# A change to a kernel

A Trainium2 kernel in raw Bass. Each change is traced through the code before it is run; then its result is given, and at the end why.

## The kernel

This version passes the check below. Parts that the changes do not touch are left out, as marked.

~~~python
from contextlib import ExitStack
import concourse.bass as bass
from concourse import mybir
F32 = mybir.dt.float32
F32R = mybir.dt.float32r
I32 = mybir.dt.int32
I16 = mybir.dt.int16
ALU = mybir.AluOpType
ACT = mybir.ActivationFunctionType
AX_X = mybir.AxisListType.X
P = 128
EPS = 1e-5
class Pos:
    def __init__(self, k, i=None, step=0):
        self.k, self.i, self.step = k, i, step
    def __add__(self, n):
        return Pos(self.k + n, self.i, self.step)
    def times(self, a, b=0):
        c = a * self.k + b
        return c if self.i is None else self.i * (a * self.step) + c
    def div(self, n):
        assert self.step % n == 0
        return Pos(self.k // n, self.i, self.step // n)
    def mod(self, n):
        assert self.step % n == 0
        return self.k % n
def wait(eng, sem, value):
    if not isinstance(value, int) or value > 0:
        eng.wait_ge(sem, value)
def gnn_moe_kernel(nc, x, src, dst, etype, basis, att, gate_w, root, bias,
                   moe_gate_wT, moe_gate_b, w1T, sb1, rb1, w2T, sb2, rb2, out):
    N, H = x.shape
# ... lines 33 to 39 left out
    NT = N // P + 1
    TAIL = N - P
    NG = NT // 2
    assert N % P and NT == 2 * NG + 1 and NT % 8 == 7
    PW = 2 * P
    NPAIR = (E + R * (PW - 1)) // PW
    ET = 2 * NPAIR
    assert NPAIR % 2 == 1
    ER, EC = 125, E // 125
    ISUB = 120 // NB
    BP = NB * ISUB
# ... lines 51 to 63 stand in the diff
    src_rows = nc.dram_tensor("src_rows", (ET, P), I16, kind="Internal").ap()
    w_dram = [nc.dram_tensor(f"w_dram{l}", (R * ISUB, P, H), F32, kind="Internal").ap() for l in range(2)]
    ctx = ExitStack()
    with ctx:
        base = nc.sbuf_base + (-nc.sbuf_base) % 64
        top = [base]
        def place(name, shape, dt=F32, at=None):
# ... lines 71 to 73 left out
            if at is None:
# ... lines 75 to 80 left out
        ones_lower = sb("ones_lower", [P, PW])
        ones, lower = ones_lower[:, 0:P], ones_lower[:, P:PW]
        before = sb("before", [P, P])
        gatew = [sb(f"gatew{l}", [P, R, H]) for l in range(2)]
        bias_b = [sb(f"bias_b{l}", [P, H]) for l in range(2)]
# ... lines 86 to 89 left out
        dst_slot = sb("dst_slot", [P, ET], I32)
        src_slot = sb("src_slot", [P, ET])
        src_row16 = sb("src_row16", [ET, P], I16)
        scat_slot = sb("scat_slot", [P, ET], I32)
        dups = sb("dups", [P, ET])
        trash_f = sb("trash_f", [P, ET])
        keep = sb("keep", [P, ET])
# ... lines 97 to 120 left out
        fill_rec = sb("fill_rec", [P, ET, 2], I32)
        zeros = sb("zeros", [P, H])
# ... lines 123 to 142 left out
        assert a6 <= a4 and e3 <= a3 <= e4
        late = max(e4, a4)
        top[0] = late
# ... lines 146 to 149 left out
        row_src = sb("row_src", [P, ET * P], I16)
        stage0, s1 = place("stage0", [P, KC, H], at=m_at)
        assert s1 <= top[0]
        xy_at = top[0]
        xin = sb("xin", [P, 4, 2, H])
        yout = sb("yout", [P, 2, 2, H])
        stage_w1, s3 = place("stage_w1", [P, KC, FH], at=xy_at)
        stage_w2, s4 = place("stage_w2", [P, FC, H], at=s3)
        assert s4 <= top[0]
# ... lines 159 to 162 left out
        xn_e = sb("xn_e", [P, 4, H])
        eh, el = sb("eh", [P, 2, H], F32R), sb("el", [P, 2, H], F32R)
        same = sb("same", [P, 2, 2, PW], F32R)
        msg = sb("msg", [P, 4, H])
        stage1, s2 = place("stage1", [P, KC, H], at=xe_at)
        assert s2 <= top[0]
        scratch = sb("scratch", [P, H])
        assert top[0] <= nc.sbuf_usable_end, (top[0], nc.sbuf_usable_end)
        th, tl = (th_a, th_b), (tl_a, tl_b)
        top[0] = late
        xr = sb("xr", [P, 2, QT, H])
        assert top[0] <= root2_end
# ... lines 175 to 194 left out
        pr = sb("pr", [P, QT, NE])
# ... lines 196 to 201 left out
        assert top[0] <= nc.sbuf_usable_end, (top[0], nc.sbuf_usable_end)
        bank = [ctx.enter_context(nc.psum_tensor(f"bank{i}", [P, 512], F32)) for i in range(8)]
        tpb, outb, wb, cnt = bank[0:2], bank[2:4], bank[4:6], bank[6]
        downb = [*wb, *tpb]
        def sem(name):
            return ctx.enter_context(nc.semaphore(name))
# ... lines 208 to 213 left out
        s_zero_rows = sem("trash_rows_zeroed")
# ... lines 215 to 231 left out
        s_norm = sem("tile_normalised")
        s_tp = sem("transposed")
        s_hi = sem("hi_written")
        s_lo = sem("lo_written")
        s_mm = sem("product_done")
# ... lines 237 to 242 stand in the diff
        s_gate = sem("gate_logit")
        s_sig = sem("gate_value")
        s_eh = sem("gated_hi")
        s_el = sem("gated_lo")
        s_scat = [sem(f"scattered{j}") for j in range(2)]
# ... lines 248 to 256 left out
        s_rs = sem("pair_rstd")
# ... lines 258 to 293 left out
        s_dn = sem("down_done")
        s_oe = sem("out_written")
        s_ost = [sem(f"out_stored{i}") for i in range(4)]
        def wait_apart(eng, sem, value):
            wait(eng, sem, value)
# ... lines 299 to 312 stand in the diff
                self.layer = LAYER[phase]
                self.T = t + START[phase]
                self.n = t + NODES_BEFORE[phase]
                self.g = t.div(2)
                self.gg = t.div(2) + (NG + 1) * self.layer
        class Pair:
            def __init__(self, phase, u):
                self.phase, self.u = phase, u
                self.layer = LAYER[phase]
                self.T = START[phase] + 2 * u
                self.U = PAIRS_BEFORE[phase] + u
                self.e = 2 * self.U
                self.two = 2 * (self.U % 2)
                self.own = 1 - u % 2
        def scattered(eng, layer):
            for j in range(2):
                eng.wait_ge(s_scat[j], 16 * NPAIR * (layer + 1))
        def pair_at(phase, u):
            return Pair(phase, u) if 0 <= u < NPAIR else None
        def later(st, ahead):
            if st.t.i is not None:
                return Step(st.phase, st.t + ahead)
# ... lines 335 to 342 stand in the diff
            for t in range(8):
                step(Step(phase, Pos(t)))
# ... lines 345 to 352 stand in the diff
            return st.t.div(2) + CS * st.layer
        def pair_rows(table, g, tiles):
            if tiles == 1:
                return table[TAIL:N, :].rearrange("(p j) d -> p j d", j=1)
            pairs = table[0:2 * P * NG, :].rearrange("(g p j) d -> g p j d", p=P, j=2)
# ... lines 358 to 363 stand in the diff
            for q in range(4):
                group(Pos(q))
            with eng.Fori(1, NQ // 4 - 1) as i:
                for k in range(4):
                    group(Pos(k, i, 4))
            for q in range(NQ - 4, NQ):
                group(Pos(q))
        def tiles_of(q):
            return QLAST if q.i is None and q.k == NQ - 1 else QT
        def missing(q):
            return q.i is None and q.k >= NQ
        block = ctx.enter_context(nc.Block())
        @block.sync
        def _(sp):
            def load_pair(phase, g):
                gg = g + (NG + 1) * LAYER[phase]
                tiles = 1 if g.i is None and g.k == NG else 2
                table = x if phase == SA else y1
                sp.dma_start(xin[:, gg.mod(4), 0:tiles, :], pair_rows(table, g, tiles)).then_inc(s_xin[gg.mod(4)], 16)
            def load_basis(layer, c):
                rows = basis[layer].rearrange("b (s i) o -> (b s) i o", s=ISUB)
                sl = slice(4 * c.k, 4 * c.k + 4) if c.i is None else bass.ds(c.times(4), 4)
                cg = c + CS * layer
                for q in (slice(0, BMAIN), slice(BMAIN, BP)):
                    sp.dma_start(basis_t[q, cg.mod(2), :, :], rows[q, sl, :]).then_inc(s_bin[cg.mod(2)], 16)
            def store_w(layer, u):
                ug = u + CS // 2 * layer
                wait(sp, s_wv, ug.times(2, 2))
                rows = w_dram[layer].rearrange("m (u c j) o -> u j m c o", c=2, j=4)
                for j in range(4):
                    if u.i is None:
                        dst_rows = rows[u.k, j]
                    else:
                        dst_rows = rows[bass.ds(u.times(1), 1), j].rearrange("u m c o -> m (u c) o")
                    sp.dma_start(dst_rows, wevac[32 * j:32 * j + R * ISUB, ug.mod(2), :, :]).then_inc(s_wst[ug.mod(2)], 16)
# ... lines 399 to 411 stand in the diff
                        else:
                            wait(sp, s_tp, st.T.times(1, 2))
                        load_pair(st.phase, st.g + 4)
                    if (st.t.i is not None or st.t.k > 1):
                        store_pair(st.phase, st.g + (-1))
                if c is not None:
                    if st.t.i is not None or st.t.k < 2 * CS - 4:
                        wait(sp, s_w, c.times(1, 1))
                        load_basis(st.layer, st.t.div(2) + 2)
                    if st.t.mod(4) == 3:
                        store_w(st.layer, st.t.div(4))
                if st.t.i is None and st.t.k in (2 * CS - 3, 2 * CS + 1):
                    first, last = (0, EARLY) if st.t.k < 2 * CS else (EARLY, CS)
                    for i in range(2):
                        sp.wait_ge(s_wst[i], 64 * (CS // 4 * st.layer + last // 4))
                    if st.layer:
                        sp.wait_ge(s_mm, C0)
                    rows = slice(4 * first, 4 * last)
                    sp.dma_start(wrl[rows, :, :].bitcast(F32),
                                 w_dram[st.layer].rearrange("m i o -> i m o")[rows]).then_inc(s_wl, 16)
            def store_pair(phase, g):
                gg = g + (NG + 1) * LAYER[phase]
                tiles = 1 if g.i is None and g.k == NG else 2
                n = g.times(2, tiles + NODES_BEFORE[phase])
# ... lines 436 to 451 stand in the diff
                sp.dma_start(t[:], a.rearrange("(p c) -> p c", p=ER)).then_inc(s_edges, 16)
            load_pair(SA, Pos(0))
            sp.dma_start(stage0[:], root[0].rearrange("(k p) o -> p k o", p=P)).then_inc(s_root[0], 16)
            for l in range(2):
                sp.dma_start(bias_b[l][:], bias[l].rearrange("(a d) -> a d", a=1).to_broadcast([P, H])).then_inc(s_small, 16)
                for s in range(R):
                    sp.dma_start(gatew[l][:, s, :], gate_w[l][s].rearrange("d a -> a d").to_broadcast([P, H])).then_inc(s_small, 16)
            for g in range(1, 4):
                load_pair(SA, Pos(g))
            for c in range(2):
                load_basis(0, Pos(c))
# ... lines 463 to 471 stand in the diff
            for c in range(1, FC):
                sp.dma_start(b1[:, c:c + 1], rb1[2 * c - 2:2 * c, :].rearrange("e (f a) -> (e f) a", a=1)).then_inc(s_sm2, 16)
            for i in range(3):
                sp.dma_start(b2[i * NR2:i * NR2 + NE, :], rb2).then_inc(s_sm2, 16)
                sp.dma_start(b2[i * NR2 + NE:(i + 1) * NR2, :], sb2).then_inc(s_sm2, 16)
            walk(sp, SA, step)
            flush_stores(SA)
            for c in range(2):
                load_basis(1, Pos(c))
            walk(sp, SC, step)
            flush_stores(SC)
            load_experts()
            def q_rows(table, q):
                if q.i is None and q.k == NQ - 1:
                    return table[N - QLAST * P:N, :].rearrange("(p j) d -> p j d", j=QLAST)
                groups = table[0:QT * P * (NQ - 1), :].rearrange("(q p j) d -> q p j d", p=P, j=QT)
                if q.i is None:
                    return groups[q.k]
                return groups[bass.ds(q.times(1), 1)].rearrange("q p j d -> p (q j) d")
            def q_tiles(q):
                return QLAST if q.i is None and q.k == NQ - 1 else QT
            def load_group(q):
                if q.i is None and q.k >= NQ:
# ... lines 495 to 497 left out
            def load_z(q):
                n = q_tiles(q)
                wait(sp, s_ost[q.mod(4)], q.div(4).times(16))
# ... lines 501 to 517 left out
            def group(q):
                if q.i is not None or q.k > 0:
# ... lines 520 to 526 left out
        def _(pool):
            pool.memset(ident[:], 0.0).then_inc(s_pool, 1)
            pool.memset(ones[:], 1.0).then_inc(s_pool, 1)
            pool.memset(zeros[:], 0.0).then_inc(s_pool, 1)
# ... lines 531 to 570 left out
            def rstd_of(r, m, mean, var, key, index, done):
                n = r.shape[-1]
                pool.tensor_scalar(r, var, EPS, None, ALU.add).then_inc(key, 1)
# ... lines 574 to 579 left out
            def pair_rstd(g):
                s, n = g.mod(4), 1 if g.i is None and g.k == NG else 2
                wait_apart(pool, s_ag, g.times(2, n))
                rstd_of(rstd[:, s, 0:n], nmr[:, s, 0:n], mv[:, s, 0:n, 0], mv[:, s, 0:n, 1], s_rs,
                        g, s_stat)
            for g in range(4):
                pair_rstd(Pos(g))
# ... lines 587 to 589 left out
            for g in range(4, pairs_done):
                pair_rstd(Pos(g))
# ... lines 592 to 595 left out
            pair_rstd(Pos(pairs_done))
# ... lines 597 to 599 left out
            pair_rstd(Pos(pairs_done + 1))
# ... lines 601 to 603 left out
            turn_g = TURN_AT // 2 + 3
            for g in range(pairs_done + 2, turn_g):
                pair_rstd(Pos(g))
            pool.wait_ge(s_row16, 1)
            pool.dma_start(src_rows, src_row16[:]).then_inc(s_srow, 16)
            pair_rstd(Pos(turn_g))
# ... lines 610 to 612 left out
            pool.dma_start(row_src[:],
                           src_rows.rearrange("(a t) p -> a (t p)", a=1).to_broadcast([P, ET * P])).then_inc(s_srcb, 16)
            def gather(pr):
                for e, t in ((pr.e, 2 * pr.u), (pr.e + 1, 2 * pr.u + 1)):
                    wait(pool, s_xn, e - 5)
                    pool.indirect_dma_start(out=gx[:, e % 6, :], out_offset=None, in_=x if pr.phase == SB else y1,
                                            in_offset=bass.IndirectOffsetOnAxis(ap=dst_slot[:, t:t + 1], axis=0))\
                        .then_inc(s_gx[e % 6], 16)
            def scatter(pr):
# ... lines 622 to 630 stand in the diff
                    pool.wait_ge(s_msg, e + 1)
                    pool.indirect_dma_start(out=y1 if pr.phase == SB else z,
                                            out_offset=bass.IndirectOffsetOnAxis(ap=scat_slot[:, t:t + 1], axis=0),
                                            in_=msg[:, e % 4, :], in_offset=None, compute_op=ALU.add)\
                        .then_inc(s_scat[e % 2], 16)
# ... lines 636 to 639 left out
            def ahead(phase, u):
                a4, a5 = pair_at(phase, u + 4), pair_at(phase, u + 5)
                if a5 and a5.u > 2:
                    gather(a5)
                if phase == SB and a4:
                    edge_root(a4)
            def edges(phase):
                for u in range(NPAIR):
                    if u:
# ... lines 649 to 664 stand in the diff
                ahead(SD, u)
            edges(SD)
            scattered(pool, 1)
            def group(q):
                if not missing(q + 3):
# ... lines 670 to 677 left out
            def add_x(q):
                n = tiles_of(q)
                wait(pool, s_zin[q.mod(4)], q.div(4).times(16, 16))
                wait(pool, s_xr[q.mod(2)], q.div(2).times(16, 16))
                zq = zr[:, q.mod(4), 0:n, :]
                pool.tensor_tensor(zq, zq, xr[:, q.mod(2), 0:n, :], ALU.add).then_inc(s_zx, 1)
# ... lines 684 to 688 left out
            walk_groups(pool, group)
        @block.scalar
        def _(act):
            act.wait_ge(s_root[0], 16)
            act.activation(root1h[:], stage0[:], ACT.Copy).then_inc(s_rooth, 1)
# ... lines 694 to 700 stand in the diff
                wait(act, s_tp, st.T.times(1, 1))
                wait(act, s_mm, st.T.times(1, -1))
                s = st.T.mod(2)
                f = ACT.Relu if st.phase == SC else ACT.Copy
                act.activation(th_a[:, s, :], tpb[s][:], f).then_inc(s_hi, 1)
            def edge_hi(pr):
                for b in range(2):
                    wait(act, s_tp, pr.T + b + 1)
                    wait(act, s_mm, pr.T - 2)
                    act.activation(th[pr.own][:, b, :], tpb[(pr.T + b) % 2][:], ACT.Copy).then_inc(s_hi, 1)
            def edge_xn(pr):
                for e in (pr.e, pr.e + 1):
                    s = e % 4
                    wait(act, s_el, e - 3)
                    if pr.phase == SB:
                        wait(act, s_est, pr.U + 1)
                        act.activation(xn_e[:, s, :], gx[:, e % 6, :], ACT.Identity, bias=enmr[:, s, :],
# ... lines 718 to 723 stand in the diff
                wait(act, s_gate, pr.e + 2)
                act.activation(gate[:, s:s + 2], logit[:, s:s + 2], ACT.Sigmoid).then_inc(s_sig, 1)
                wait(act, s_sig, pr.U + 1)
                if pr.u:
                    wait(act, s_tp, pr.T)
                for j in range(2):
                    act.activation(eh[:, j, :], xn_e[:, s + j, :], ACT.Copy, scale=gate[:, s + j:s + j + 1]).then_inc(s_eh, 1)
            def message(pr, j):
                e = pr.e + j
                wait(act, s_mm, pr.T + j + 1)
                wait(act, s_scat[j], 16 * (pr.U - 1))
                act.activation(msg[:, e % 4, :], outb[(pr.T + j) % 2][:], ACT.Copy).then_inc(s_msg, 1)
            def w_evac(c):
                u = c.div(2)
                wait(act, s_w, c.times(1, 1))
                if c.mod(2) == 0:
                    wait(act, s_wst[u.mod(2)], u.div(2).times(64))
                act.activation(wevac[:, u.mod(2), c.mod(2), :], wb[c.mod(2)][:], ACT.Copy).then_inc(s_wv, 1)
            def w_hi(layer, m):
                act.wait_ge(s_wl, 32 * (layer + 1))
# ... lines 744 to 752 left out
            def pair_step(phase, u):
                a1, a2, a3 = (pair_at(phase, u + n) for n in (1, 2, 3))
                if u > 0:
                    message(Pair(phase, u - 1), 1)
# ... lines 757 to 762 left out
                if u >= 0:
                    message(Pair(phase, u), 0)
                if phase == SD and u >= NPAIR - 5:
                    n = 2 * (u - (NPAIR - 5))
                    expert_hi(n)
                    expert_hi(n + 1)
            def step(st):
                a1, a2 = later(st, 1), later(st, 2)
                lead = lead_in(st)
                if a1:
# ... lines 773 to 778 stand in the diff
                if st.t.i is None:
                    if st.phase == SA and st.t.k == 1:
                        act.wait_ge(s_root[1], 16)
                        act.activation(root2h[:], stage1[:], ACT.Copy).then_inc(s_rooth, 1)
                    if W_SPLIT_AT <= st.t.k < W_SPLIT_AT + R * ISUB // 2:
                        for m in range(2):
                            w_hi(st.layer, 2 * (st.t.k - W_SPLIT_AT) + m)
                if lead:
                    pair_step(*lead)
            norm(Step(SA, Pos(0)))
            norm(Step(SA, Pos(1)))
            hi(Step(SA, Pos(0)))
# ... lines 791 to 797 stand in the diff
                pair_step(SD, u)
            message(Pair(SD, NPAIR - 1), 1)
            scattered(act, 1)
            def q_norm(q):
                n = tiles_of(q)
# ... lines 803 to 814 left out
            def gelu(q, c):
# ... lines 816 to 819 left out
                act.activation(gel[:, u % 2, 0:n], outb[u % 2][:, 0:n], ACT.Gelu,
# ... lines 821 to 869 left out
        def _(pe):
            def product(out_ap, hi_t, lo_t, hi_m, lo_m, ks, start=True, stop=True):
                ks = list(ks)
                for k in ks:
                    for a, b in ((hi_t, hi_m), (lo_t, hi_m), (hi_t, lo_m)):
                        first = start and k == ks[0] and a is hi_t and b is hi_m
                        last = stop and k == ks[-1] and b is lo_m
                        ins = pe.matmul(out_ap, a(k), b(k), start=first, stop=last)
                return ins
            pe.wait_ge(s_const, 1)
            pe.wait_ge(s_cnt, 1)
            pe.matmul(cnt[0:ER, 0:1], before[0:ER, 0:ER], e_scan[:, EC - 1:EC], start=True, stop=True)
            pe.matmul(cnt[:, 1:2], ones[0:ER, :], e_scan[:, EC - 1:EC], start=True, stop=True).then_inc(s_cnt, 1)
# ... lines 883 to 889 stand in the diff
                    if st.t.mod(2) == 0:
                        wait(pe, s_xin[st.gg.mod(4)], st.gg.div(4).times(16, 16))
                    source = xin[:, st.gg.mod(4), st.t.mod(2), :]
                for k in range(KC):
                    ins = pe.transpose(tpb[s][:, k * P:(k + 1) * P], source[:, k * P:(k + 1) * P], ident[:])
                ins.then_inc(s_tp, 1)
            def edge_turn(pr):
                wait(pe, s_same, 2 * pr.U + 2)
                wait(pe, s_el, pr.e + 2)
                for b in range(2):
                    wait(pe, s_lo, pr.T + b - 1)
                    for k in (2 * b, 2 * b + 1):
                        o = tpb[(pr.T + b) % 2][:, (k % 2) * PW:(k % 2 + 1) * PW]
                        for j in range(2):
                            m = same[:, pr.U % 2, j, :]
                            pe.matmul(o, eh[:, j, k * P:(k + 1) * P], m, start=j == 0, stop=False)
                            ins = pe.matmul(o, el[:, j, k * P:(k + 1) * P], m, start=False, stop=j == 1)
                    ins.then_inc(s_tp, 1)
# ... lines 908 to 915 stand in the diff
                product(outb[s][:], lambda k: th_a[:, s, k * P:(k + 1) * P], lambda k: tl_a[:, s, k * P:(k + 1) * P],
                        lambda k: rh[:, k, :], lambda k: rl[:, k, :], range(KC)).then_inc(s_mm, 1)
            def edge_multiply(pr):
                wait(pe, s_lo, pr.T + 2)
                r = pe.value_load(rel[0:1, pr.u:pr.u + 1], min_val=0, max_val=R - 1)
                def w(t):
                    return lambda k: t[:, bass.ds(r * ISUB + k, 1), :].rearrange("p m o -> p (m o)")
                for j in range(2):
# ... lines 924 to 930 stand in the diff
            def w_rows(c, layer):
                wait(pe, s_bin[c.mod(2)], c.div(2).times(32, 32))
                wait(pe, s_wv, c.times(1, -1))
                for j in range(4):
                    ins = pe.matmul(wb[c.mod(2)][32 * j:32 * j + 32, :], att_block[layer][:], basis_t[:, c.mod(2), j, :],
                                    start=True, stop=True, tile_position=(0, 32 * j))
                ins.then_inc(s_w, 1)
            def step(st):
                a1 = later(st, 1)
                lead = lead_in(st)
                if st.phase == SA and st.t.i is None and st.t.k == TURN_AT:
                    pe.wait_ge(s_slots, 2)
                    pe.transpose(bank[7][0:ET, 0:P], src_slot[:], ident[:]).then_inc(s_turned, 1)
                if a1:
                    transpose(a1)
                if lead and lead[1] == -1:
                    edge_turn(Pair(lead[0], 0))
                if st.t.i is None and st.t.k == 0:
                    pe.wait_ge(s_rootl, st.layer + 1)
                multiply(st)
                c = w_step(st)
                if c is not None:
                    w_rows(c, st.layer)
            def pair_step(phase, u):
                a1 = pair_at(phase, u + 1)
                if a1:
                    edge_turn(a1)
                if u == 0:
                    pe.wait_ge(s_wlo, R * ISUB * (LAYER[phase] + 1))
                edge_multiply(Pair(phase, u))
            transpose(Step(SA, Pos(0)))
# ... lines 962 to 967 stand in the diff
                pair_step(SD, u)
            scattered(pe, 1)
            pe.wait_ge(s_ewl, 2 * FC)
            pe.wait_ge(s_qs, 1)
            def q_transpose(q, k):
# ... lines 973 to 981 left out
            def up(q, c):
# ... lines 983 to 988 left out
                product(outb[u % 2][:, 0:n], lambda k: w1h[:, k, c * P:(c + 1) * P], lambda k: w1l[:, k, c * P:(c + 1) * P],
# ... lines 990 to 1027 left out
            def group(q):
                nxt = q + 1
                for c in range(FC):
                    if q.i is not None or q.k or c > 1:
# ... lines 1032 to 1053 left out
        def _(dve):
# ... lines 1055 to 1062 left out
            dve.tensor_tensor_scan(e_scan[:], ones[0:ER, 0:EC], e_zero[:], 0.0, ALU.mult, ALU.add).then_inc(s_cnt, 1)
# ... lines 1064 to 1069 left out
            link(dve.tensor_scalar(n_col[:, 1:2], n_col[:, 0:1], PW - 1, None, ALU.add))
# ... lines 1071 to 1073 left out
            link(dve.tensor_scalar(n_colf[:, 3:4], n_colf[:, 2:3], float(PW), None, ALU.mult))
            link(dve.tensor_tensor(e_f[:, 0, :], e_scan[:], e_zero[:], ALU.subtract))
            link(dve.tensor_scalar(e_f[:, 0, :], e_f[:, 0, :], n_colf[0:ER, 0:1], None, ALU.add))
            link(dve.tensor_tensor(e_f[:, 1, :], e_iota[:], e_f[:, 0, :], ALU.subtract))
            link(dve.tensor_scalar(e_f[:, 1, :], e_f[:, 1, :], n_colf[0:ER, 3:4], None, ALU.add))
            link(dve.tensor_tensor(e_f[:, 2, :], e_f[:, 0, :], e_f[:, 1, :], ALU.subtract))
            link(dve.tensor_tensor(e_f[:, 2, :], e_f[:, 2, :], e_zero[:], ALU.mult))
            link(dve.tensor_tensor(e_i[:, 0, :], e_f[:, 2, :], e_f[:, 1, :], ALU.add))
            dve.tensor_scalar(e_i[:, 1, :], e_i[:, 0, :], P - 1, None, ALU.bitwise_and)
            link(dve.tensor_scalar(e_i[:, 2, :], e_i[:, 0, :], 7, None, ALU.logical_shift_right))
            dve.scalar_tensor_tensor(out=e_pos[:], in0=e_i[:, 1, :], scalar=float(ET), in1=e_i[:, 2, :],
                                     op0=ALU.mult, op1=ALU.add).then_inc(s_pos, 1)
            dve.wait_ge(s_recl, 16 * 2 * R)
            link(dve.tensor_reduce(sub_mask[:], ident[0:BP, 0:BP].rearrange("p (b s) -> p s b", s=ISUB), AX_X, ALU.add))
# ... lines 1088 to 1093 left out
            def pair_stats(st):
                par, j = st.gg.mod(4), st.t.mod(2)
                n = 1 if is_tail(st) else 2
                if j == 0:
                    wait(dve, s_xin[par], st.gg.div(4).times(16, 16))
                dve.bn_stats(bn[:, par, j, :], xin[:, par, j, :]).then_inc(s_bn, 1)
                if j == n - 1:
                    wait_apart(dve, s_bn, st.n.times(1, 1))
                    for i in range(n):
                        dve.bn_aggr(mv[:, par, i, :], bn[:, par, i, :]).then_inc(s_ag, 1)
            def lo(st):
                wait(dve, s_hi, st.T.times(1, 1))
                s = st.T.mod(2)
                if st.phase == SC:
                    ins = dve.scalar_tensor_tensor(out=tl_a[:, s, :], in0=tpb[s][:], scalar=0.0, in1=th_a[:, s, :].bitcast(F32),
                                                   op0=ALU.max, op1=ALU.subtract)
                else:
                    ins = dve.tensor_tensor(tl_a[:, s, :], tpb[s][:], th_a[:, s, :].bitcast(F32), ALU.subtract)
                ins.then_inc(s_lo, 1)
            def edge_turned_lo(pr):
                for b in range(2):
                    wait(dve, s_hi, pr.T + b + 1)
                    dve.tensor_tensor(tl[pr.own][:, b, :], tpb[(pr.T + b) % 2][:], th[pr.own][:, b, :].bitcast(F32),
# ... lines 1117 to 1128 stand in the diff
                    wait(dve, s_gx[e % 6], 16 * (e // 6 + 1))
                    wait(dve, s_xn, e - 3)
                    dve.bn_stats(ebn[:, s, :], gx[:, e % 6, :]).then_inc(s_ebn, 1)
                for e in (pr.e, pr.e + 1):
                    dve.wait_ge(s_ebn, e + 1)
# ... lines 1134 to 1136 left out
                dve.tensor_scalar(erstd[:, s, 0], emv[:, s, 1], EPS, None, ALU.add).then_inc(s_ers, 1)
# ... lines 1138 to 1142 left out
            def edge_gate(pr):
                r = dve.value_load(rel[0:1, pr.u:pr.u + 1], min_val=0, max_val=R - 1)
                for e in (pr.e, pr.e + 1):
# ... lines 1146 to 1148 left out
                    dve.scalar_tensor_tensor(out=scratch[:], in0=xn_e[:, s, :], scalar=1.0,
                                             in1=gatew[pr.layer][:, bass.ds(r, 1), :].rearrange("p r d -> p (r d)"),
                                             op0=ALU.mult, op1=ALU.mult, accum_out=logit[:, s:s + 1]).then_inc(s_gate, 1)
            def edge_lo(pr):
                for j in range(2):
                    s = pr.two + j
                    dve.wait_ge(s_eh, pr.e + j + 1)
                    dve.scalar_tensor_tensor(out=el[:, j, :], in0=xn_e[:, s, :], scalar=gate[:, s:s + 1],
                                             in1=eh[:, j, :].bitcast(F32), op0=ALU.mult, op1=ALU.subtract).then_inc(s_el, 1)
            def edge_same(pr):
                if pr.U > 1:
                    dve.wait_ge(s_tp, pr.T - 2 if pr.u > 1 else (pr.u + 1) * 2 + B0 + ET - 4)
                rows = row_src[:, pr.u * PW:(pr.u + 1) * PW]
# ... lines 1162 to 1165 left out
            def w_lo(layer, m):
                dve.wait_ge(s_wh, R * ISUB * layer + m + 1)
# ... lines 1168 to 1178 left out
            def find_repeats(first, count):
                for t in range(first, first + count):
                    first_row, masked = (t // 2 * PW, ones_lower[:, 0:PW]) if t % 2 else (t * P, lower[:])
# ... lines 1182 to 1186 left out
            def scatter_rows():
                dve.wait_ge(s_dup, ET)
# ... lines 1189 to 1191 left out
                dve.tensor_tensor(scat_slot[:], dups[:], trash_f[:], ALU.add).then_inc(s_sidx, 1)
            def pair_step(phase, u):
                a1, a2, a3, a4 = (pair_at(phase, u + n) for n in (1, 2, 3, 4))
                if a2:
                    edge_same(a2)
                if a3 and phase == SB:
                    edge_shift(a3)
# ... lines 1199 to 1205 stand in the diff
                    edge_gate(a3)
                if a4 and phase == SB:
                    edge_stats(a4)
                if phase == SD and u >= NPAIR - 5:
                    expert_lo(u - (NPAIR - 5))
            def step(st):
                a1, a4, b1_ = (later(st, n) for n in (1, 4, -1))
                lead = lead_in(st)
                if a1:
                    lo(a1)
                if b1_:
# ... lines 1217 to 1222 stand in the diff
                        dve.tensor_tensor(root2l[:], stage1[:], root2h[:].bitcast(F32), ALU.subtract).then_inc(s_rootl, 1)
                    if st.phase == SA and st.t.k == TURN_AT + 1:
                        dve.wait_ge(s_turned, 1)
                        dve.tensor_copy(src_row16[:], bank[7][0:ET, 0:P]).then_inc(s_row16, 1)
                    if st.phase == SA and st.t.k == REPEATS_AT:
                        dve.wait_ge(s_srcb, 16)
                    if st.phase == SA and REPEATS_AT <= st.t.k < REPEATS_AT + ET // 3:
                        find_repeats(3 * (st.t.k - REPEATS_AT), 3)
                    if st.phase == SA and st.t.k == REPEATS_AT + ET // 3:
                        scatter_rows()
                    if W_SPLIT_AT <= st.t.k < W_SPLIT_AT + R * ISUB // 2:
                        for m in range(2):
                            w_lo(st.layer, 2 * (st.t.k - W_SPLIT_AT) + m)
                if lead:
                    pair_step(*lead)
            for t in range(2):
                pair_stats(Step(SA, Pos(t)))
            dve.wait_ge(s_rooth, 1)
            dve.tensor_tensor(root1l[:], stage0[:], root1h[:].bitcast(F32), ALU.subtract).then_inc(s_rootl, 1)
            for t in range(2, 4):
                pair_stats(Step(SA, Pos(t)))
            lo(Step(SA, Pos(0)))
# ... lines 1245 to 1250 stand in the diff
                pair_step(SD, u)
            dve.wait_ge(s_mm, D0 + ET)
            for n in range(FC, 2 * FC):
                expert_lo(n)
            dve.wait_ge(s_sm2, 16 * (2 + FC + 6))
# ... lines 1256 to 1258 left out
            dve.scalar_tensor_tensor(out=b2r[:], in0=b2lo[:], scalar=lo_row[:, 0:1], in1=b2r[:].bitcast(F32),
                                     op0=ALU.mult, op1=ALU.add).then_inc(s_chain, 1)
# ... lines 1261 to 1264 left out
            for k in range(KC):
                dve.tensor_copy(gwp[:, k, :], zeros[:, 0:P])
            for i in range(2):
                ins = dve.tensor_copy(cwt[:, i, :], zeros[:])
# ... lines 1269 to 1309 left out
            def route_a(q, chain):
# ... lines 1311 to 1313 left out
                chain(dve.tensor_reduce(lgs[:, 0:n, :], parts, AX_X, ALU.add))
                chain(dve.tensor_tensor(lg[:, 0:n, :], lgs[:, 0:n, :],
                                        gbias[:].rearrange("p (a e) -> p a e", a=1).to_broadcast([P, n, NE]), ALU.add))
# ... lines 1317 to 1321 left out
            def route_b(q, chain):
                n = tiles_of(q)
                wait(dve, s_ex, q.times(1, 1))
                chain(dve.tensor_reduce(sm[:, 0:n], ex[:, 0:n, :], AX_X, ALU.add))
# ... lines 1326 to 1342 left out
            def q_out(q, j):
                wait(dve, s_dn, q.times(QT, j + 1))
                zt = zr[:, q.mod(4), j, :]
                dve.tensor_tensor(zt, downb[j][:], zt, ALU.add).then_inc(s_oe, 1)
# ... lines 1347 to 1369 left out
            for j in range(QT):
                ins = dve.tensor_tensor(zr[:, 0, j, :], zr[:, 0, j, :], xr[:, 0, j, :], ALU.add)
# ... lines 1372 to 1380 left out
def kernel(**inputs):
# ... lines 1382 to 1391 left out
    laid["gate_wT"] = f["ffn_gate_w"].T
    laid["w1T"] = _np.concatenate([f["ffn_sw1"].reshape(-1, d), f["ffn_rw1"].reshape(-1, d)]).T
# ... lines 1394 to 1408 left out
~~~

## The check

Each version is built for the chip and then run in the instruction-level simulator with its race detector on. The run must end, and the outputs must be finite and agree with the reference within bounds. A version can fail by a data race, a semaphore race, a deadlock, NaN or inf, wrong values, a read of memory that it has not written, or a refusal by the build. The simulator fills memory that was never written with NaN and refuses most reads of bytes that still belong to an earlier tile.

## Change 1, to the kernel above

~~~diff
--- before.py
+++ after.py
@@ -51,13 +51,17 @@
     BMAIN = BP // 16 * 16
     CS = P // 4
     EARLY = 28
-    TURN_AT, REPEATS_AT, W_SPLIT_AT = 48, 56, 68
+    TURN_AT, REPEATS_AT, W_SPLIT_AT = 48, 55, 68
     TRASH = N
     NQ = N // (4 * P) + 1
     QT = 4
     QLAST = 3
-    A0, B0, C0, D0 = 0, NT, NT + ET, 2 * NT + ET
-    SA, SB, SC, SD = "A", "B", "C", "D"
+    LATE = 5
+    NA = NT - LATE
+    assert NA % 2 == 0 and LATE < 8
+    A0, B0, L0, C0, D0 = 0, NA, NA + ET, NT + ET, 2 * NT + ET
+    SA, SB, SL, SC, SD = "A", "B", "late A", "C", "D"
+    NSTORE = [16 * ((NA // 2 + 1) // 2), 16 * (NA // 4)]
     y1 = nc.dram_tensor("y1", (N + PW, H), F32, kind="Internal").ap()
     z = nc.dram_tensor("z", (N + PW, H), F32, kind="Internal").ap()
     records = nc.dram_tensor("records", (P * ET, 2), I32, kind="Internal").ap()
@@ -237,6 +241,7 @@
         s_y = sem("y_written")
         s_msg = sem("message_written")
         s_ystore = [sem(f"y_stored{i}") for i in range(2)]
+        s_late = sem("late_rows_added")
         s_gx = [sem(f"gathered{i}") for i in range(6)]
         s_est = sem("edge_stats_known")
         s_xn = sem("edge_rows_normalised")
@@ -299,14 +304,19 @@
             if not isinstance(value, int):
                 eng.sem_inc(s_apart[0 if eng.engine == mybir.EngineType.DVE else 1], 1)
         def phase_of(S):
-            for name, first, count in ((SA, A0, NT), (SC, C0, NT)):
-                if first <= S < first + count:
-                    return name, S - first
+            for name, t0, t1 in ((SA, 0, NA), (SL, NA, NT), (SC, 0, NT)):
+                if START[name] + t0 <= S < START[name] + t1:
+                    return name, S - START[name]
             return None, 0
-        START = {SA: A0, SB: B0, SC: C0, SD: D0}
-        NODES_BEFORE = {SA: 0, SC: NT}
+        START = {SA: A0, SB: B0, SL: L0 - NA, SC: C0, SD: D0}
+        NODES_BEFORE = {SA: 0, SL: 0, SC: NT}
         PAIRS_BEFORE = {SB: 0, SD: NPAIR}
-        LAYER = {SA: 0, SB: 0, SC: 1, SD: 1}
+        LAYER = {SA: 0, SB: 0, SL: 0, SC: 1, SD: 1}
+        LAST = {SA: NA - 1, SC: NT - 1}
+        def stored(i, layer):
+            return NSTORE[i] + 16 * (NG + 1) // 2 * layer
+        def buffer_free(i, gg):
+            return gg.div(2).times(16, NSTORE[i] - 16 * (NG + 1) // 2 if gg.k > NG else 0)
         class Step:
             def __init__(self, phase, t):
                 self.phase, self.t = phase, t
@@ -335,8 +345,9 @@
             name, k = phase_of(st.T.k + ahead)
             return Step(name, Pos(k)) if name == st.phase else None
         def lead_in(st):
-            if st.t.i is None and st.t.k >= NT - 9 and (NT - 1 - st.t.k) % 2 == 0:
-                return (SB if st.phase == SA else SD), -1 - (NT - 1 - st.t.k) // 2
+            left = LAST[st.phase] - st.t.k if st.t.i is None and st.phase in LAST else -1
+            if 0 <= left < 9 and left % 2 == 0:
+                return (SB if st.phase == SA else SD), -1 - left // 2
             return None
         def walk(eng, phase, step):
             stop = 2 * CS - 16
@@ -345,8 +356,11 @@
             with eng.Fori(1, stop // 8) as i:
                 for k in range(8):
                     step(Step(phase, Pos(k, i, 8)))
-            for t in range(stop, NT):
+            for t in range(stop, LAST[phase] + 1):
                 step(Step(phase, Pos(t)))
+        zero_rows = [(y1, r) for r in range(NA * P, N + PW, P)] + [(z, r) for r in range(N, N + PW, P)]
+        zero_stores = len(zero_rows)
+        LATE_DMAS = (LATE + 1) // 2
         def w_step(st):
             if st.t.mod(2) == 0 or (st.t.i is None and st.t.k >= 2 * CS):
                 return None
@@ -358,6 +372,7 @@
             if g.i is None:
                 return pairs[g.k]
             return pairs[bass.ds(g.times(1), 1)].rearrange("g p j d -> p (g j) d")
+        late_steps = [Step(SL, Pos(t)) for t in range(NA, NT)]
         def is_tail(st):
             return st.t.i is None and st.t.k == NT - 1
         def walk_groups(eng, group):
@@ -399,13 +414,15 @@
             def step(st):
                 if st.phase == SC and st.t.i is None and st.t.k == 0:
                     scattered(sp, 0)
-                    sp.wait_ge(s_norm, NT)
                     for g in range(4):
+                        sp.wait_ge(s_norm, min(NT, 2 * (NG - 3 + g) + 2))
                         load_pair(SC, Pos(g))
                 j = st.t.mod(2)
                 c = w_step(st)
                 if j == 0:
                     more = st.t.i is not None or st.g.k + 4 <= NG
+                    if st.phase == SC and st.t.i is None and st.g.k + 4 == NA // 2:
+                        sp.wait_ge(s_late, 16 * LATE_DMAS)
                     if more:
                         if st.phase == SA:
                             wait(sp, s_norm, st.n.times(1, 2))
@@ -436,16 +453,15 @@
                 wait(sp, s_y, n)
                 if tiles == 1:
                     before_gg = gg + (-1)
-                    sp.wait_ge(s_ystore[before_gg.mod(2)], 16 * (before_gg.k // 2 + 1))
+                    sp.wait_ge(s_ystore[before_gg.mod(2)], buffer_free(before_gg.mod(2), before_gg) + 16)
                 table = y1 if phase == SA else z
                 sp.dma_start(pair_rows(table, g, tiles), yout[:, gg.mod(2), 0:tiles, :]).then_inc(s_ystore[gg.mod(2)], 16)
             def flush_stores(phase):
-                for g in range(NG, NG + 1):
-                    store_pair(phase, Pos(g))
+                store_pair(phase, Pos(LAST[phase] // 2))
             def load_experts():
                 sp.wait_ge(s_mm, D0)
-                sp.wait_ge(s_ystore[0], 16 * (NG + 1))
-                sp.wait_ge(s_ystore[1], 16 * (NG + 1))
+                for i in range(2):
+                    sp.wait_ge(s_ystore[i], stored(i, 1))
                 sp.dma_start(stage_w1[:], w1T.rearrange("(k p) f -> p k f", p=P)).then_inc(s_stw, 16)
                 sp.dma_start(stage_w2[:], w2T.rearrange("(c p) d -> p c d", p=P)).then_inc(s_stw, 16)
             for t, a in ((e_type, etype), (e_src, src), (e_dst, dst)):
@@ -463,9 +479,9 @@
             sp.dma_start(stage1[:], root[1].rearrange("(k p) o -> p k o", p=P)).then_inc(s_root[1], 16)
             sp.wait_ge(s_const, 1)
             sp.dma_start(records.rearrange("(p t) c -> p t c", p=P), fill_rec[:]).then_inc(s_fill, 16)
-            for table in (y1, z):
-                for i in range(2):
-                    sp.dma_start(table[N + i * P:N + (i + 1) * P, :], zeros[:]).then_inc(s_zero_rows, 16)
+            for table, r in zero_rows:
+                n = min(P, N + PW - r)
+                sp.dma_start(table[r:r + n, :], zeros[0:n, :]).then_inc(s_zero_rows, 16)
             sp.dma_start(gw[:], moe_gate_wT.rearrange("(k p) e -> p k e", p=P)).then_inc(s_sm2, 16)
             sp.dma_start(gbias[:], moe_gate_b.rearrange("(a e) -> a e", a=1).to_broadcast([P, NE])).then_inc(s_sm2, 16)
             sp.dma_start(b1[:, 0:1], sb1.rearrange("n (f a) -> (n f) a", a=1)).then_inc(s_sm2, 16)
@@ -622,9 +638,9 @@
                 if pr.u == 0:
                     if pr.phase == SB:
                         pool.wait_ge(s_sidx, 1)
-                        pool.wait_ge(s_zero_rows, 64)
+                        pool.wait_ge(s_zero_rows, 16 * zero_stores)
                     for i in range(2):
-                        pool.wait_ge(s_ystore[i], 16 * (NG + 1) // 2 * (pr.layer + 1))
+                        pool.wait_ge(s_ystore[i], stored(i, pr.layer))
                 for j in range(2):
                     wait(pool, s_scat[j], 16 * pr.U)
                 for e, t in ((pr.e, 2 * pr.u), (pr.e + 1, 2 * pr.u + 1)):
@@ -649,16 +665,25 @@
                         scatter(Pair(phase, u - 1))
                     ahead(phase, u)
                 scatter(Pair(phase, NPAIR - 1))
-            for g in range(turn_g + 1, NG - 1):
+            for g in range(turn_g + 1, NA // 2 - 1):
                 pair_rstd(Pos(g))
-            for u in range(3):
-                gather(Pair(SB, u))
-            for g in range(NG - 1, NG + 1):
-                pair_rstd(Pos(g))
+                if g == NA // 2 - 5:
+                    for u in range(3):
+                        gather(Pair(SB, u))
             for u in range(-4, 0):
                 ahead(SB, u)
+                if NA // 2 + u + 3 < NG:
+                    pair_rstd(Pos(NA // 2 + u + 3))
+            pair_rstd(Pos(NG))
             edges(SB)
             scattered(pool, 0)
+            for g in range(NA // 2, NG):
+                pool.wait_ge(s_y, 2 * g + 2)
+                pool.dma_start(pair_rows(y1, Pos(g), 2), yout[:, g % 2, :, :], accum_op=ALU.add).then_inc(s_late, 16)
+            pool.wait_ge(s_y, NT)
+            again = P - N % P
+            pool.dma_start(y1[TAIL + again:N, :], xn_e[again:P, 0, :], accum_op=ALU.add).then_inc(s_late, 16)
+            pool.wait_ge(s_late, 16 * LATE_DMAS)
             for u in range(3):
                 gather(Pair(SD, u))
             for u in range(-4, 0):
@@ -694,7 +719,10 @@
             def norm(st):
                 par, j = st.gg.mod(4), st.t.mod(2)
                 wait(act, s_stat, st.gg.times(1, 1))
-                wait(act, s_tp, st.T.times(1, -1))
+                if st.phase == SL and st.t.k < NA + 2:
+                    wait(act, s_tp, st.t.k - 1)
+                else:
+                    wait(act, s_tp, st.T.times(1, -1))
                 act.activation(xn_a[:, st.t.mod(2), :], xin[:, par, j, :], ACT.Identity,
                                bias=nmr[:, par, j:j + 1], scale=rstd[:, par, j:j + 1]).then_inc(s_norm, 1)
             def hi(st):
@@ -718,6 +746,8 @@
                                        scale=erstd[:, s, :]).then_inc(s_xn, 1)
                     else:
                         wait(act, s_gx[e % 6], 16 * (e // 6 + 1))
+                        if pr.u == 0:
+                            act.wait_ge(s_late, 16 * LATE_DMAS)
                         act.activation(xn_e[:, s, :], gx[:, e % 6, :], ACT.Relu).then_inc(s_xn, 1)
             def edge_gated(pr):
                 s = pr.two
@@ -773,6 +803,8 @@
                     hi(a1)
                 if a2 and st.phase == SA:
                     norm(a2)
+                elif st.phase == SA:
+                    norm(Step(SL, st.t + 2))
                 c = w_step(st)
                 if c is not None:
                     w_evac(c)
@@ -791,7 +823,13 @@
             walk(act, SA, step)
             for u in range(NPAIR):
                 pair_step(SB, u)
+            hi(late_steps[0])
             message(Pair(SB, NPAIR - 1), 1)
+            for st in late_steps:
+                if not is_tail(st):
+                    hi(Step(SL, st.t + 1))
+                if st.t.k + 2 < NT:
+                    norm(Step(SL, st.t + 2))
             hi(Step(SC, Pos(0)))
             walk(act, SC, step)
             for u in range(NPAIR):
@@ -883,7 +921,7 @@
             def transpose(st):
                 s = st.T.mod(2)
                 wait(pe, s_lo, st.T.times(1, -1))
-                if st.phase == SA:
+                if st.layer == 0:
                     wait(pe, s_norm, st.n.times(1, 1))
                     source = xn_a[:, st.t.mod(2), :]
                 else:
@@ -908,8 +946,8 @@
             def multiply(st):
                 s = st.T.mod(2)
                 wait(pe, s_lo, st.T.times(1, 1))
-                if st.phase == SC and st.t.i is None and st.t.k < 2:
-                    pe.wait_ge(s_msg, ET - 1 + st.t.k)
+                if st.phase == SL and st.t.k < NA + 2:
+                    pe.wait_ge(s_msg, ET - 1 + st.t.k - NA)
                 else:
                     wait(pe, s_y, st.n.times(1, -1))
                 rh, rl = (root1h, root1l) if st.layer == 0 else (root2h, root2l)
@@ -924,7 +962,7 @@
                     if pr.u:
                         pe.wait_ge(s_msg, pr.e + j - 1)
                     else:
-                        pe.wait_ge(s_y, NT * (pr.layer + 1) - 1 + j)
+                        pe.wait_ge(s_y, (NT + NT if pr.layer else NA) - 1 + j)
                     def turned(t):
                         return lambda k: t[pr.own][:, k // 2, (k % 2) * PW + j * P:(k % 2) * PW + (j + 1) * P]
                     product(outb[(pr.T + j) % 2][:], turned(th), turned(tl), w(wrh), w(wrl), range(KC)).then_inc(s_mm, 1)
@@ -962,6 +1000,11 @@
             walk(pe, SA, step)
             for u in range(NPAIR):
                 pair_step(SB, u)
+            transpose(late_steps[0])
+            for st in late_steps:
+                if not is_tail(st):
+                    transpose(Step(SL, st.t + 1))
+                multiply(st)
             transpose(Step(SC, Pos(0)))
             walk(pe, SC, step)
             for u in range(NPAIR):
@@ -1117,12 +1160,15 @@
                                       ALU.subtract).then_inc(s_lo, 1)
             def y_out(st):
                 wait(dve, s_mm, st.T.times(1, 1))
-                if st.t.mod(2) == 0:
-                    wait(dve, s_ystore[st.gg.mod(2)], st.gg.div(2).times(16))
+                apart = st.phase == SL and is_tail(st)
+                if st.t.mod(2) == 0 and not apart:
+                    wait(dve, s_ystore[st.gg.mod(2)], buffer_free(st.gg.mod(2), st.gg))
                 if st.t.i is None and st.t.k == 0 and st.phase == SA:
                     dve.wait_ge(s_small, 16 * 2 * (R + 1))
-                dve.tensor_tensor(yout[:, st.gg.mod(2), st.t.mod(2), :], outb[st.T.mod(2)][:], bias_b[st.layer][:],
-                                  ALU.add).then_inc(s_y, 1)
+                if st.t.i is None and st.t.k in (0, 2) and st.phase == SC:
+                    dve.wait_ge(s_late, 16 * LATE_DMAS)
+                target = xn_e[:, 0, :] if apart else yout[:, st.gg.mod(2), st.t.mod(2), :]
+                dve.tensor_tensor(target, outb[st.T.mod(2)][:], bias_b[st.layer][:], ALU.add).then_inc(s_y, 1)
             def edge_stats(pr):
                 for e in (pr.e, pr.e + 1):
                     s = e % 4
@@ -1199,7 +1245,8 @@
                 if a1:
                     edge_turned_lo(a1)
                 if u == 0:
-                    y_out(Step(SA if phase == SB else SC, Pos(NT - 1)))
+                    nodes = SA if phase == SB else SC
+                    y_out(Step(nodes, Pos(LAST[nodes])))
                 if a2:
                     edge_lo(a2)
                 if a3:
@@ -1217,6 +1264,10 @@
                     y_out(b1_)
                 if a4 and st.phase == SA:
                     pair_stats(a4)
+                elif st.phase == SA:
+                    pair_stats(Step(SL, st.t + 4))
+                    if st.t.k + 1 == NA:
+                        pair_stats(late_steps[-1])
                 if st.t.i is None:
                     if st.phase == SA and st.t.k == 1:
                         dve.wait_ge(s_rooth, 2)
@@ -1245,6 +1296,11 @@
             walk(dve, SA, step)
             for u in range(NPAIR):
                 pair_step(SB, u)
+            lo(late_steps[0])
+            for st in late_steps:
+                if not is_tail(st):
+                    lo(Step(SL, st.t + 1))
+                y_out(st)
             lo(Step(SC, Pos(0)))
             walk(dve, SC, step)
             for u in range(NPAIR):
~~~

### Trace

1. Hunks in order.
- Constants: REPEATS_AT 56→55, LATE=5, NA=NT-5, new phase SL, NSTORE.
- s_late is added.
- phase_of and START are changed, LAST, stored and buffer_free are added, and lead_in is anchored on LAST.
- walk stops at LAST; zero_rows covers y1 from NA*P.
- sp: SC loads wait on s_norm per pair, and on s_late from pair NA//2.
- sp: store waits and flush are changed, and there are more zero stores.
- pool: gathers and pair_rstd are reordered; accumulating DMAs from yout and xn_e into y1.
- act, pe, dve: late norm, hi, transpose, multiply, lo and y_out after SB.
- y_out of the tail goes to xn_e slot 0.

2. Numbers. N, E and R are not printed. NT % 8 == 7; NT=79, ET=54 and R=3 serve as a working case. Then NA=74, NG=39, B0=74, L0=128, C0=133, D0=212. Does the work tied to fixed steps still fit before step 73? scatter_rows runs at 55+ET//3 = 73, so it fits, and the move from 56 matches this exactly. The weight split runs at 68 to 68+2R-1 = 73 for R=3. With R=4 the steps 74 and 75 would be lost and pe would stall on s_wlo. R is in omitted lines, so this stays a residual risk. That both fits end exactly at 73 is consistent with intent.

3. Store counts. SA stores pairs 0..36: 19 on yout 0 and 18 on yout 1. NSTORE = [16*19, 16*18], which agrees. buffer_free for late gg=37 (buffer 1) is 18*16=288; for gg=38 it is 304. For SC gg=40: 320+304-320=304; gg=41: 288; gg=79: 624+288-320=592=37*16, that is 18+19 stores. The tail's wait in store_pair, gg=78: 624-16+16=624=39*16. stored(i,1) gives 39 and 38 stores. In Fori, k of gg is at least 40 for SC, so `gg.k > NG` selects correctly.

4. T counters. START[SL]=L0-NA=54, so t=74 has T=128. At SA t=72, later(st,2) gives T=74, phase None, so `norm(Step(SL, st.t + 2))` runs for 74 and 75. Their s_tp waits are 73 and 74: transposes 72 and 73 have read xn_a's two slots. For t=76 the wait is T-1=129, which is the transpose of 74. All fit.

5. Pool order against dve and act. turn_g=27, so the loop runs 28..35 and contains 32, where the first gathers go. Then: edge_root(0), rstd 36, edge_root(1), rstd 37, gather 3, edge_root(2), rstd 38, gather 4, edge_root(3), rstd 39. dve's leads fall at t=65,67,69,71,73. edge_stats(0) is at t=67 and gather 0 needs only the stats of tiles 64,65 (t=60,61). rstd 36 needs tiles 72,73 (t=68,69, before that step's pair_step). edge_shift(1) at t=71 needs edge_root(1), which precedes rstd 37. act's norm(74) at t=72 needs rstd 37: tiles 74,75 at t=70,71, before pair_step(-2). rstd 38 needs tile 77 at t=73, ahead of edge_shift(2), whose edge_root(2) comes earlier on pool. Tile 78 is also taken at t=73. No cycle appears.

6. xin. SA still loads pairs 37..39 at t=66,68,70. SC pair g overwrites the slot of pair 36+g; waits are s_norm 74, 76, 78, 79, which are exactly those pairs' norms.

7. Entering SB. edge_multiply at u=0 waits s_y 73 and 74; outb[0] held tile 72 and outb[1] held 73. y_out(73) runs in dve's pair_step(0). For SD: 157 and 158, where T=210 is SC tile 77 with s_y count 157. Both agree.

8. Late pass. pe: transpose(74) waits s_lo 127 and s_norm 75. hi(74) waits s_tp 129 and s_mm 127; th_a was last used by pair 25 (own 0), products up to 126, so it is free; pair 26 uses th_b. multiply(74), (75) wait s_msg 53 and 54, freeing outb[0], outb[1] from edges 52 and 53. multiply(76) waits s_y 75. act's hi(late 0) stands before message(26,1), which pe's multiply(74) does not need, and it unblocks dve's lo. The middle trip: transpose(76) needs lo 129 and norm(76), which act issues after hi(75); hi(76) needs s_mm 129, issued by pe before transpose(76). The last trip, 78, skips the successor calls under is_tail. This chain advances.

9. SC start: multiply(t=0) waits s_y 78; T=133 uses outb[1], last T=131, tile 77, count 78. t=1 waits 79. b1_ at t=0 maps T=132 to SL and returns None.

10. DRAM y1. Rows 9472 upward are zeroed by 7 stores (the last of 16 rows in the working case) plus 2 for z, and scatter waits 16*zero_stores. Rows below come from stores, with both s_ystore totals waited. The accumulating DMAs follow scattered(pool, 0), as the Trainium skill's DMA page demands for an accumulate beside other accesses of the same bytes. The three late DMAs are disjoint: the tail uses xn_e[again:P], and TAIL+again = N - N%P, the first row after those of pair 38.

11. Readers of late rows. SD gathers follow pool's own wait on s_late 48. sp waits s_late before loading SC pair 37, at t=66, outside Fori; pairs 0..36 touch only rows below 9472. Only the full 48 is awaited, so the increments of several DMAs in flight mislead nobody; the Trainium skill warns about intermediate counts.

12. Reused SBUF. SC y_out waits s_late at t=0 and t=2 before overwriting yout 0 and 1. xn_e slot 0: the last SB readers are act's eh of edge 52, covered by dve's s_eh wait, and dve itself. SD's first edge_xn on act waits s_late before any xn_e write. dve's write is announced by s_y = NT, awaited by pool.

13. Operands. Accumulate is issued from pool, the SWDGE queue the skill's DMA page requires, fp32 to fp32. The keyword `accum_op` cannot be checked. Placement of xn_a and gx is in omitted lines: xn_a now lives through SB and gathers start slightly earlier. A hidden overlay with th_b or other edge buffers would race; no printed line shows one.

14. Other waits. edge_same for U=27, 28 waits s_tp 126 and 128, the turns of pairs 25 and 26. wrl of layer 1 waits s_mm C0=133, which now includes the late products.

15. Weighing. No fault is found in the printed lines. The riskiest new access is the accumulation of late rows into y1 beside scatters and later gathers; `scattered(pool, 0)` and the s_late waits close it. The residue is R against W_SPLIT_AT and the unseen overlays. The forecast is a pass.

Verdict before the run: it passes the check (chance of passing: 80 in 100).

### Result

The version passed the check.

## Why change 1 passed

A near version deadlocked:

~~~text
DeadlockException: Deadlock detected!
simulate(): machine quiescent with 9 timeline(s) still parked — deadlock:
  Core 0: DVE waits for SP, SP waits for PE, PE waits for DVE.
  The program has branches, so an instruction said to be still to come may never run.
  Core 0: DVE is stuck at I-14863 (TensorTensor, kernel.py:1170): y_stored1 (Sem137) is 288 and must be >= 304. SP I-558 (DMACopy, kernel.py:458) would add 16, but comes 11 instructions after I-541, where SP is stuck; 11 more instructions would add to it.
[cut]
~~~

From that version to this one:

~~~diff
--- before.py
+++ after.py
@@ -1161,5 +1161,6 @@
             def y_out(st):
                 wait(dve, s_mm, st.T.times(1, 1))
-                if st.t.mod(2) == 0:
+                apart = st.phase == SL and is_tail(st)
+                if st.t.mod(2) == 0 and not apart:
                     wait(dve, s_ystore[st.gg.mod(2)], buffer_free(st.gg.mod(2), st.gg))
                 if st.t.i is None and st.t.k == 0 and st.phase == SA:
@@ -1167,5 +1168,5 @@
                 if st.t.i is None and st.t.k in (0, 2) and st.phase == SC:
                     dve.wait_ge(s_late, 16 * LATE_DMAS)
-                target = xn_e[:, 0, :] if st.phase == SL and is_tail(st) else yout[:, st.gg.mod(2), st.t.mod(2), :]
+                target = xn_e[:, 0, :] if apart else yout[:, st.gg.mod(2), st.t.mod(2), :]
                 dve.tensor_tensor(target, outb[st.T.mod(2)][:], bias_b[st.layer][:], ALU.add).then_inc(s_y, 1)
             def edge_stats(pr):
~~~

The easiest place to break was the last late tile. NSTORE[1] is `16 * (NA // 4)`. The message's 288 gives NA//4 = 18; with the asserts, NT = 79, NA = 74 and NG = 39.

Only the 37 A pairs are stored through `s_ystore` in layer 0: 19 on buffer 0 (304), 18 on buffer 1 (288). Late pairs leave yout through pool's accumulating DMAs, which increment `s_late`.

In y_out, gg 37 asks buffer 1 for 288 and gg 38 asks buffer 0 for 304, both reached. The tail, gg 39, would ask buffer 1 for 19*16 = 304, one store more than layer 0 makes.

The near version asked exactly that: "y_stored1 (Sem137) is 288 and must be >= 304". The next increment is an SP store behind I-541, where SP waits for PE and PE for DVE. By the printed order PE can get no further than the first product of phase C: multiply first waits on `s_lo` for `lo(Step(SC, Pos(0)))`, which DVE issues only after the tail's y_out.

This version adds `and not apart`. The skip is sound because the tail's target is `xn_e[:, 0, :]`, so no yout buffer has to be free; yout 1 still holds pair 37. Pool reads xn_e only after `pool.wait_ge(s_y, NT)`, and `s_late` guards its reuse. The rule comes from the code's own counts and the message.

On a chip. No chip run of this version is shown, and a pass in the simulator leaves that open.

The trace in hindsight. Step 3 counted the stores rightly, 304 and 288, and cleared gg 37 and 38, but left out gg 39, the one whose count would be 304 against 288. Step 8 took trip 78 through `is_tail` for its successors without quoting `and not apart`, so "This chain advances" lacked the line it depends on. Step 12 did close the xn_e reuse.

The result settles the `accum_op` keyword and, for this input, the fit before step 73 and the hidden placements of step 13, as far as the simulator checks. Steps 2, 5 and 13 rested partly on left-out lines or guessed sizes; NT = 79 is borne out by the message.

To carry over. When some tiles leave by another route than the stores a buffer semaphore counts, recount every wait on that semaphore through the last tile, and check that a tile written elsewhere does not wait for it.
